# A change to a kernel

A Trainium2 kernel in raw Bass. Each change is traced through the code before it is run; then its result is given, and at the end why.

## The inputs

The reference program's inputs, by name, type and shape:

~~~text
L0_attn_x: float32 [32, 256, 128]
L0_attn_ln_w: float32 [128]
L0_attn_ln_b: float32 [128]
L0_attn_wq: float32 [16, 128, 8]
L0_attn_wk: float32 [16, 128, 8]
L0_attn_wv: float32 [16, 128, 8]
L0_attn_wo: float32 [128, 128]
L0_ffn_W: float32 [128, 128]
L0_ffn_b: float32 [128]
L0_ffn_lora_down: float32 [4, 100]
L0_ffn_lora_up: float32 [50, 4]
L0_ffn_down_aux: float32 [100, 128]
L0_ffn_up_aux: float32 [128, 50]
~~~

## The kernel

This version passes the check below. Parts that the changes do not touch are left out, as marked.

~~~python
from contextlib import ExitStack
import concourse.bass as bass
from concourse import mybir
F32 = mybir.dt.float32
BF16 = mybir.dt.bfloat16
ALU = mybir.AluOpType
ACT = mybir.ActivationFunctionType
P = 128
BATCHES, SEQ, D = 32, 256, 128
HEADS = 16
HD = D // HEADS
NB = SEQ // P
PARTS = 3
PART_ROWS = PARTS * HD
SPLIT_ROWS = PARTS * PART_ROWS
MAX_PARTS = 2
SCORE_ROWS = SPLIT_ROWS + MAX_PARTS
GROUP = 4
GROUPS = HEADS // GROUP
HALF = HEADS // 2
VW = P // GROUP
PW = SEQ + P
EPS = 1e-5
SCALE = float(HD) ** -0.5
LOWEST = -3.0e38
RING = 3
FIRST, LAST = -3, BATCHES + 2
LOOP_FROM = 4
LOOP_TO = LOOP_FROM + (BATCHES - 4 - LOOP_FROM) // RING * RING
RANK, DDIM, UDIM = 4, 100, 50
class Iteration:
    def __init__(self, eng, base, u, cache):
        self.eng, self.base, self.u, self.cache = eng, base, u, cache
        self.static = isinstance(base, int)
    def runs(self, offset):
        return not self.static or 0 <= self.base + self.u + offset < BATCHES
    def batch(self, offset):
        return self.base + (self.u + offset)
    def ring(self, offset):
        return ((self.base if self.static else LOOP_FROM) + self.u + offset) % RING
    def done(self, offset, per=1):
        c = self.u + offset + 1
        if self.static:
            return max(0, per * (self.base + c))
        if (c, per) not in self.cache:
            self.cache[c, per] = self.eng.snap((self.base + c) * per if per > 1 else self.base + c)
        return self.cache[c, per]
def iterate(eng, step):
    for it in range(FIRST, LOOP_FROM):
        step(Iteration(eng, it, 0, {}))
    with eng.Fori(LOOP_FROM, LOOP_TO - RING + 1, RING) as base:
        cache = {}
        for u in range(RING):
            step(Iteration(eng, base, u, cache))
    for it in range(LOOP_TO, LAST + 1):
        step(Iteration(eng, it, 0, {}))
def build(nc, x, ln_w, ln_b, wq, wk, wv, wo, w_t, bias, down_t, up_t, down_aux, up_aux_t, out):
    with ExitStack() as ctx:
        def sb(name, shape, dt=F32):
            return ctx.enter_context(nc.sbuf_tensor(name, shape, dt))
        def sem(name):
            return ctx.enter_context(nc.semaphore(name))
        def sems(name, n):
            return [sem(f"{name}{i}") for i in range(n)]
        max_bank = [ctx.enter_context(nc.psum_tensor(f"max_bank{i}", [P, 512], F32)) for i in range(2)]
        score_bank = [ctx.enter_context(nc.psum_tensor(f"score_bank{i}", [P, 512], F32)) for i in range(2)]
        pv_bank = [ctx.enter_context(nc.psum_tensor(f"pv_bank{i}", [P, 512], F32)) for i in range(2)]
        bank6 = ctx.enter_context(nc.psum_tensor("bank6", [P, 512], F32))
        bank7 = ctx.enter_context(nc.psum_tensor("bank7", [P, 512], F32))
        ident = sb("ident", [P, P])
# ... lines 71 to 73 left out
        wq_s, wk_s, wv_s, wo_s = (sb(n, [P, D]) for n in ("wq_s", "wk_s", "wv_s", "wo_s"))
        wf_s = sb("wf_s", [P, D])
# ... lines 76 to 83 left out
        xa = sb("xa", [P, NB, D])
        power = sb("power", [P, NB])
        st1, mv1, ve1, rs1 = sb("st1", [P, NB, 6]), sb("mv1", [P, NB, 2]), sb("ve1", [P, NB]), sb("rs1", [P, NB])
        xhat = sb("xhat", [P, NB, D])
        yT = sb("yT", [P, SEQ])
# ... lines 89 to 95 left out
        mT = [sb(f"mT{i}", [MAX_PARTS * HALF, SEQ], BF16) for i in range(2)]
        probs = sb("probs", [P, HEADS, 2 * SEQ])
        pv_s = [sb(f"pv_s{i}", [P, SEQ]) for i in range(2)]
        rden = sb("rden", [P, NB, GROUP])
        attn = sb("attn", [P, NB, D])
        attnT = sb("attnT", [P, SEQ])
        xr = sb("xr", [P, NB, D])
        z = sb("z", [P, NB, D])
        st2, mv2, ve2, rs2 = sb("st2", [P, NB, 6]), sb("mv2", [P, NB, 2]), sb("ve2", [P, NB]), sb("rs2", [P, NB])
        nm2 = sb("nm2", [P, NB])
        x1 = sb("x1", [P, NB, D])
        x1b = sb("x1b", [P, NB, D])
        x1T = sb("x1T", [P, SEQ])
        f = sb("f", [P, NB, D])
        st3, mv3, ve3, rs3 = sb("st3", [P, NB, 6]), sb("mv3", [P, NB, 2]), sb("ve3", [P, NB]), sb("rs3", [P, NB])
        y = sb("y", [P, NB, D])
        q_rows = nc.dram_tensor("q_rows", [(PART_ROWS + MAX_PARTS) * HEADS, SEQ], BF16).ap()
        k_rows = nc.dram_tensor("k_rows", [(2 * PARTS - 1) * P, SEQ], BF16).ap()
# ... lines 114 to 117 left out
        s_low = sem("low_rank_product")
        s_lowc = sem("low_rank_copied")
        s_xa, s_xr, s_st = sem("xa_loaded"), sem("xr_loaded"), sem("y_stored")
        s_ve1, s_ve2, s_ve3 = (sem(f"variance_plus_eps{i}") for i in (1, 2, 3))
        s_stat1, s_mv1, s_rs1, s_xhat = sem("stats1"), sem("mean_var1"), sem("rstd1"), sem("xhat_ready")
        s_xT, s_yT = sem("xT_in_bank6"), sem("yT_ready")
        s_qk, s_p1, s_rest, s_p2, s_p3 = (sem("qk_in_bank6"), sem("parts1_ready"), sem("rest_ready"),
# ... lines 125 to 127 left out
        s_v, s_vx = sem("v_in_bank6"), sem("v_ext_ready")
        s_mscore, s_mread = sems("max_scores_in_bank_h", HEADS), sems("row_max_of_h", HEADS)
        s_mp1, s_mp2 = sems("max_part1_", 2), sems("max_part2_", 2)
        s_mTp, s_mT = sems("maxT_in_bank", 2), sems("maxT_ready", 2)
        s_mrow = sems("max_rows_loaded", 2)
        s_score, s_exp = sems("scores_in_bank_h", HEADS), sems("exp_of_h", HEADS)
        s_mask = sems("probs_masked_group", GROUPS)
        s_pv, s_pvs = sems("pv_in_bank_group", GROUPS), sems("pv_copied_group", GROUPS)
        s_ot, s_rden, s_norm = sems("pvT_in_bank7_group", GROUPS), sems("rden_group", GROUPS), sems("attn_group", GROUPS)
        s_aT, s_aTs = sem("attnT_in_bank7"), sem("attnT_ready")
        s_wo, s_z = sem("out_in_bank7"), sem("z_ready")
        s_stat2, s_mv2, s_rs2, s_nm2, s_x1 = sem("stats2"), sem("mean_var2"), sem("rstd2"), sem("shift2"), sem("x1_ready")
        s_x1b, s_x1T, s_x1Ts = sem("x1_plus_bias"), sem("x1T_in_bank6"), sem("x1T_ready")
        s_ff, s_f = sem("linear_in_bank6"), sem("f_ready")
        s_stat3, s_mv3, s_rs3, s_y = sem("stats3"), sem("mean_var3"), sem("rstd3"), sem("y_ready")
        weights = [(wq_s, wq), (wk_s, wk), (wv_s, wv), (wo_s, wo), (w_raw, w_t), (lnw_s, ln_w), (lnb_s, ln_b),
                   (bias_row, bias), (down_s, down_t), (up_s, up_t), (daux_s, down_aux), (uaux_s, up_aux_t)]
        N_W = 16 * len(weights)
        N_CONST = 7
        EXPAND = 16 * 2 * PARTS
        STORES = 16 * 3
        MAX_ROWS = 16 * MAX_PARTS
        s_passed = {e: sem(f"waits_passed_{e}") for e in ("sp", "pool", "dve")}
        def alone(eng, name):
            eng.sem_inc(s_passed[name], 1)
        block = ctx.enter_context(nc.Block())
        def rows(dram, batch):
            return dram[bass.ds(batch, 1), :, :].rearrange("o (n p) d -> p (o n) d", p=P)
        @block.sync
        def _(sp):
# ... lines 158 to 182 left out
            def step(it):
                if it.runs(0):
                    max_rows(it, 1, 0)
                if it.runs(-3):
                    sp.wait_ge(s_y, it.done(-3))
                    sp.dma_start(rows(out, it.batch(-3)), y[:, :, :]).then_inc(s_st, 16)
                if it.runs(2):
                    sp.wait_ge(s_expand, it.done(1, EXPAND))
                    alone(sp, "sp")
                    sp.wait_ge(s_p3, it.done(2))
                    store_parts(it)
                    sp.wait_ge(s_score[HEADS - 1], it.done(-1))
                    alone(sp, "sp")
                    sp.wait_ge(s_stored, it.done(2, STORES))
                    expand(it)
                if it.runs(1):
                    max_rows(it, 0, 1)
                if it.runs(4):
                    sp.wait_ge(s_xhat, it.done(3))
                    sp.dma_start(xa[:, :, :], rows(x, it.batch(4))).then_inc(s_xa, 16)
                if it.runs(0):
                    sp.wait_ge(s_z, it.done(-1))
                    sp.dma_start(xr[:, :, :], rows(x, it.batch(0))).then_inc(s_xr, 16)
            iterate(sp, step)
            sp.wait_ge(s_st, 16 * BATCHES)
        @block.gpsimd
        def _(pool):
# ... lines 210 to 222 left out
            def split_max(it, half, offset):
                pool.wait_ge(s_mread[half * HALF + HALF - 1], it.done(offset))
                pool.wait_ge(s_mTp[half], it.done(offset - 1))
                alone(pool, "pool")
                pool.tensor_copy(mpart[half][:, :, 0, :], rowmax[half][:, :, :]).then_inc(s_mp1[half], 1)
                pool.wait_ge(s_mp1[half], it.done(offset))
                pool.tensor_tensor(mpart[half][:, :, 1, :], rowmax[half][:, :, :], mpart[half][:, :, 0, :],
                                   ALU.subtract).then_inc(s_mp2[half], 1)
            def mask(it, group, offset):
                for h in range(GROUP * group, GROUP * group + GROUP):
                    pool.wait_ge(s_exp[h], it.done(offset))
                alone(pool, "pool")
                t = probs[:, GROUP * group:GROUP * group + GROUP, :].rearrange("p h (c s) -> p (h c) s", s=SEQ)[:, :, 0:P]
                pool.affine_select(out=t, in_=t, compare_op=ALU.is_ge, fill=0.0, base=0,
                                   pattern=[[0, GROUP * NB], [1, P]], channel_multiplier=-1)\
                    .then_inc(s_mask[group], 1)
            def rstd(it, ve, rs, added, signal, offset):
                pool.wait_ge(added, it.done(offset))
                pool.tensor_tensor(rs[:, :], ve[:, :], power[:, :], ALU.pow).then_inc(signal, 1)
            def normalise(it, source, stats, scale, target, ready, offset):
                for n in range(NB):
                    ins = pool.tensor_scalar(target[:, n, :], source[:, n, :], stats[:, n, 0:1], scale[:, n:n + 1],
                                             ALU.subtract, ALU.mult)
                ins.then_inc(ready, 1)
            def step(it):
                if it.runs(0):
                    split_max(it, 1, 0)
                if it.runs(-1):
                    mask(it, GROUPS - 1, -1)
                if it.runs(-2):
                    rstd(it, ve2, rs2, s_ve2, s_rs2, -2)
                if it.runs(-3):
                    rstd(it, ve3, rs3, s_ve3, s_rs3, -3)
                    pool.wait_ge(s_rs3, it.done(-3))
                    pool.wait_ge(s_st, it.done(-4, 16))
                    alone(pool, "pool")
                    normalise(it, f, mv3, rs3, y, s_y, -3)
                if it.runs(0):
                    mask(it, 0, 0)
                if it.runs(2):
                    pool.wait_ge(s_p2, it.done(2))
                    pool.tensor_tensor(parts[:, 2, :, :], rest[:, :, :], parts[:, 1, :, :],
                                       ALU.subtract).then_inc(s_p3, 1)
                if it.runs(-2):
                    pool.wait_ge(s_x1, it.done(-2))
                    pool.wait_ge(s_f, it.done(-3))
                    pool.tensor_tensor(x1b[:, :, :], x1[:, :, :],
                                       bias_s[:, :].rearrange("p (o d) -> p o d", o=1).to_broadcast([P, NB, D]),
                                       ALU.add).then_inc(s_x1b, 1)
                if it.runs(1):
                    split_max(it, 0, 1)
                if it.runs(0):
                    mask(it, 1, 0)
                if it.runs(3):
                    rstd(it, ve1, rs1, s_ve1, s_rs1, 3)
                    pool.wait_ge(s_rs1, it.done(3))
                    pool.wait_ge(s_xT, it.done(2))
                    alone(pool, "pool")
                    normalise(it, xa, mv1, rs1, xhat, s_xhat, 3)
                if it.runs(0):
                    mask(it, 2, 0)
            iterate(pool, step)
        @block.scalar
        def _(act):
            def bank6_and_7(it, h):
# ... lines 288 to 291 left out
                        .then_inc(s_yT, 1)
                if h == 1 and it.runs(-1):
                    copy_pv(it, 2, -1)
                if h == 6 and it.runs(-2):
                    act.wait_ge(s_rs2, it.done(-2))
                    act.wait_ge(s_nm2, it.done(-2))
                    act.wait_ge(s_x1T, it.done(-3))
                    act.wait_ge(s_x1b, it.done(-3))
                    for n in range(NB):
                        ins = act.activation(x1[:, n, :], z[:, n, :], ACT.Identity, bias=nm2[:, n:n + 1],
                                             scale=rs2[:, n:n + 1])
                    ins.then_inc(s_x1, 1)
                if h == 3 and it.runs(2):
                    act.wait_ge(s_qk, it.done(2))
                    act.wait_ge(s_stored, it.done(1, STORES))
                    act.activation(parts[:, 0, :, :], bank6[:, :].rearrange("p (a s) -> p a s", a=2), ACT.Copy)\
                        .then_inc(s_p1, 1)
                if h == 4 and it.runs(0):
                    copy_maxT(it, 1, 0, bank7)
                if h == 5 and it.runs(-1):
                    copy_pv(it, 3, -1)
                if h == 5 and it.runs(2):
                    act.wait_ge(s_rest, it.done(2))
                    act.activation(parts[:, 1, :, :], rest[:, :, :], ACT.Copy).then_inc(s_p2, 1)
                if h == 6 and it.runs(2):
                    act.wait_ge(s_v, it.done(2))
                    act.wait_ge(s_pv[GROUPS - 1], it.done(-1))
                    act.wait_ge(s_const2, 2)
                    act.activation(v_ext[it.ring(2)][:, :, :, 0:HD],
                                   bank6[:, 0:SEQ].rearrange("p (n h e) -> p n h e", n=NB, h=HEADS), ACT.Copy)\
                        .then_inc(s_vx, 1)
                if h == 9 and it.runs(-2):
                    act.wait_ge(s_x1T, it.done(-2))
                    act.wait_ge(s_ff, it.done(-3))
                    act.activation(x1T[:, :], bank6[:, 0:SEQ], ACT.Copy).then_inc(s_x1Ts, 1)
                if h == 9 and it.runs(0):
                    copy_pv(it, 0, 0)
                if h == 10 and it.runs(-1):
                    act.wait_ge(s_aT, it.done(-1))
                    act.wait_ge(s_wo, it.done(-2))
                    act.activation(attnT[:, :], bank7[:, 0:SEQ], ACT.Copy).then_inc(s_aTs, 1)
                if h == 12 and it.runs(1):
                    copy_maxT(it, 0, 1, bank6)
                if h == 13 and it.runs(0):
                    copy_pv(it, 1, 0)
            def copy_pv(it, group, offset):
                act.wait_ge(s_pv[group], it.done(offset))
                act.wait_ge(s_ot[(group + 2) % GROUPS], it.done(offset if group >= 2 else offset - 1))
                act.activation(pv_s[group % 2][:, :], pv_bank[group % 2][:, 0:SEQ], ACT.Copy)\
                    .then_inc(s_pvs[group], 1)
            def copy_maxT(it, half, offset, bank):
                act.wait_ge(s_mTp[half], it.done(offset))
                act.wait_ge(s_mrow[half], it.done(offset - 1, MAX_ROWS))
                act.activation(mT[half][:, :], bank[:, :].bitcast(BF16)[0:MAX_PARTS * HALF, 0:SEQ], ACT.Copy)\
                    .then_inc(s_mT[half], 1)
            def step(it):
                for h in range(HEADS):
                    if it.runs(0):
                        act.wait_ge(s_score[h], it.done(0))
                        act.wait_ge(s_pv[h // GROUP], it.done(-1))
                        act.activation(probs[:, h, 0:PW], score_bank[h % 2][:, 0:PW], ACT.Exp, scale=SCALE)\
                            .then_inc(s_exp[h], 1)
                    bank6_and_7(it, h)
# ... lines 355 to 357 left out
        def _(dve):
# ... lines 359 to 377 left out
            def stats(source, st, signal):
                for n in range(NB):
                    ins = dve.bn_stats(st[:, n, :], source[:, n, :])
                ins.then_inc(signal, 1)
            def aggregate(st, mv, signal):
                for n in range(NB):
                    ins = dve.bn_aggr(mv[:, n, :], st[:, n, :])
                ins.then_inc(signal, 1)
            def add_eps(mv, ve, signal):
                dve.tensor_scalar(ve[:, :], mv[:, :, 1:2].rearrange("p n o -> p (n o)"), EPS, None, ALU.add)\
                    .then_inc(signal, 1)
            def pvT():
                return bank7[:, 0:SEQ].rearrange("p (n g w) -> p n g w", n=NB, g=GROUP)
            def reciprocal(it, group, offset):
                dve.wait_ge(s_ot[group], it.done(offset))
                dve.reciprocal(rden[:, :, :], pvT()[:, :, :, HD]).then_inc(s_rden[group], 1)
            def divide(it, group, offset):
                dve.wait_ge(s_rden[group], it.done(offset))
                if group == 0:
                    dve.wait_ge(s_aT, it.done(offset - 1))
                o = attn[:, :, group * GROUP * HD:(group + 1) * GROUP * HD].rearrange("p n (g e) -> p n g e", g=GROUP)
                dve.tensor_tensor(o, pvT()[:, :, :, 0:HD],
                                  rden[:, :, :].rearrange("p n (g o) -> p n g o", o=1).to_broadcast([P, NB, GROUP, HD]),
                                  ALU.mult).then_inc(s_norm[group], 1)
            NORMS = {6: (2, -1), 8: (3, -1), 12: (0, 0), 0: (1, -1)}
            def side(it, h):
                if h == 0 and it.runs(-2):
                    dve.wait_ge(s_stat2, it.done(-2))
                    alone(dve, "dve")
                    aggregate(st2, mv2, s_mv2)
                if h == 1 and it.runs(-3):
                    dve.wait_ge(s_mv3, it.done(-3))
                    add_eps(mv3, ve3, s_ve3)
                if h == 1 and it.runs(-2):
                    dve.wait_ge(s_mv2, it.done(-2))
                    add_eps(mv2, ve2, s_ve2)
                if h == 4 and it.runs(-2):
                    dve.wait_ge(s_rs2, it.done(-2))
                    dve.scalar_tensor_tensor(out=nm2[:, :], in0=mv2[:, :, 0:1].rearrange("p n o -> p (n o)"), scalar=-1.0,
                                             in1=rs2[:, :], op0=ALU.mult, op1=ALU.mult).then_inc(s_nm2, 1)
                if h == 4 and it.runs(2):
                    dve.wait_ge(s_p1, it.done(2))
                    dve.wait_ge(s_p3, it.done(1))
                    dve.tensor_tensor(rest[:, :, :], bank6[:, :].rearrange("p (a s) -> p a s", a=2),
                                      parts[:, 0, :, :], ALU.subtract).then_inc(s_rest, 1)
                if h == 8 and it.runs(3):
                    dve.wait_ge(s_xa, it.done(3, 16))
                    stats(xa, st1, s_stat1)
                if h == 9 and it.runs(3):
                    dve.wait_ge(s_stat1, it.done(3))
                    alone(dve, "dve")
                    aggregate(st1, mv1, s_mv1)
                if h == 10 and it.runs(3):
                    dve.wait_ge(s_mv1, it.done(3))
                    add_eps(mv1, ve1, s_ve1)
                if h == 14 and it.runs(-2):
                    dve.wait_ge(s_ff, it.done(-2))
                    dve.wait_ge(s_x1b, it.done(-2))
                    dve.wait_ge(s_y, it.done(-3))
                    dve.tensor_tensor(f[:, :, :], bank6[:, 0:SEQ].rearrange("p (n d) -> p n d", n=NB), x1b[:, :, :],
                                      ALU.add).then_inc(s_f, 1)
                if h == 15 and it.runs(-2):
                    dve.wait_ge(s_f, it.done(-2))
                    stats(f, st3, s_stat3)
                if h == 14 and it.runs(-1):
                    dve.wait_ge(s_wo, it.done(-1))
                    dve.wait_ge(s_xr, it.done(-1, 16))
                    dve.wait_ge(s_x1, it.done(-2))
                    dve.scalar_tensor_tensor(out=z[:, :, :], in0=xr[:, :, :], scalar=2.0,
                                             in1=bank7[:, 0:SEQ].rearrange("p (n d) -> p n d", n=NB),
                                             op0=ALU.mult, op1=ALU.add).then_inc(s_z, 1)
                if h == 0 and it.runs(-3):
                    dve.wait_ge(s_stat3, it.done(-3))
                    alone(dve, "dve")
                    aggregate(st3, mv3, s_mv3)
                if h == 15 and it.runs(-1):
                    dve.wait_ge(s_z, it.done(-1))
                    stats(z, st2, s_stat2)
            def step(it):
                for h in range(HEADS):
                    group, offset = NORMS.get(h, (None, 0))
                    if group is not None and it.runs(offset):
                        reciprocal(it, group, offset)
                    if it.runs(1):
                        half, c = h // HALF, h % HALF
                        dve.wait_ge(s_mscore[h], it.done(1))
                        if c == 0:
                            dve.wait_ge(s_mp2[half], it.done(0))
                        alone(dve, "dve")
                        for n, (a, b) in enumerate(((0, P), (P, PW))):
                            ins = dve.tensor_tensor_reduce(max_bank[h % 2][:, a:b], max_bank[h % 2][:, a:b],
                                                           causal[:, SEQ - (b - a):SEQ], 1.0, LOWEST, ALU.add, ALU.max,
                                                           rowmax[half][:, n, c:c + 1])
                        ins.then_inc(s_mread[h], 1)
                    if group is not None and it.runs(offset):
                        divide(it, group, offset)
                    side(it, h)
            iterate(dve, step)
        @block.tensor
        def _(pe):
# ... lines 478 to 506 left out
            def pv(it, group, offset, n):
                r = it.ring(offset)
                if n == 0:
                    pe.wait_ge(s_mask[group], it.done(offset))
                    pe.wait_ge(s_pvs[(group + 2) % GROUPS], it.done(offset if group >= 2 else offset - 1))
                    if group == 0:
                        pe.wait_ge(s_vx, it.done(offset))
                for g in range(GROUP):
# ... lines 515 to 518 left out
                                    start=(n == 0), stop=(n == NB - 1), skip_group_check=True)
                if n == NB - 1:
                    ins.then_inc(s_pv[group], 1)
            def transpose2(bank, source, signal):
                for n in range(NB):
                    ins = pe.transpose(bank[:, n * P:n * P + P], source(n), ident[:, :])
                ins.then_inc(signal, 1)
            def pv_transpose(it, group, offset):
                pe.wait_ge(s_pvs[group], it.done(offset))
                transpose2(bank7, lambda n: pv_s[group % 2][:, n * P:n * P + P], s_ot[group])
            def max_transpose(it, half, offset, bank):
                pe.wait_ge(s_mp2[half], it.done(offset))
                for n in range(NB):
                    ins = pe.transpose(bank[:, :].bitcast(BF16)[0:MAX_PARTS * HALF, n * P:n * P + P],
                                       mpart[half][:, n, :, :].rearrange("p a h -> p (a h)"), ident_b[:, :])
                ins.then_inc(s_mTp[half], 1)
            def in_bank6(it, h):
                if h == 0 and it.runs(2):
                    pe.wait_ge(s_f, it.done(-3))
                    pe.wait_ge(s_mT[0], it.done(0))
                    pe.wait_ge(s_vx, it.done(1))
                    pe.wait_ge(s_xhat, it.done(2))
                    transpose2(bank6, lambda n: xhat[:, n, :], s_xT)
                if h == 2 and it.runs(2):
                    pe.wait_ge(s_yT, it.done(2))
                    pe.matmul(bank6[:, 0:SEQ], wq_s[:, :], yT[:, :], start=True, stop=True)
                    pe.matmul(bank6[:, SEQ:2 * SEQ], wk_s[:, :], yT[:, :], start=True, stop=True).then_inc(s_qk, 1)
                if h == 5 and it.runs(2):
                    pe.wait_ge(s_rest, it.done(2))
                    for n in range(NB):
                        ins = pe.matmul(bank6[:, n * D:n * D + D], yT[:, n * P:n * P + P], wv_s[:, :],
                                        start=True, stop=True)
                    ins.then_inc(s_v, 1)
                if h == 8 and it.runs(-2):
                    if it.runs(2):
                        pe.wait_ge(s_vx, it.done(2))
                    else:
                        pe.wait_ge(s_mT[0], min(it.done(0), BATCHES))
                        pe.wait_ge(s_vx, BATCHES)
                        pe.wait_ge(s_f, it.done(-3))
                    pe.wait_ge(s_x1, it.done(-2))
                    transpose2(bank6, lambda n: x1[:, n, :], s_x1T)
                if h == 11 and it.runs(1):
                    pe.wait_ge(s_vx, it.done(2) if it.runs(2) else BATCHES)
                    pe.wait_ge(s_x1Ts, it.done(-2))
                    max_transpose(it, 0, 1, bank6)
                if h == 13 and it.runs(-2):
                    pe.wait_ge(s_mT[0], it.done(1) if it.runs(1) else BATCHES)
                    pe.wait_ge(s_x1Ts, it.done(-2))
                    for n in range(NB):
                        ins = pe.matmul(bank6[:, n * D:n * D + D], x1T[:, n * P:n * P + P], wf_s[:, :],
                                        start=True, stop=True)
                    ins.then_inc(s_ff, 1)
            def in_bank7(it, h):
                if h == 3 and it.runs(0):
                    pe.wait_ge(s_norm[1], it.done(-1))
                    max_transpose(it, 1, 0, bank7)
                if h == 5 and it.runs(-1):
                    pe.wait_ge(s_norm[1], it.done(-1))
                    pe.wait_ge(s_mT[1], it.done(0) if it.runs(0) else BATCHES)
                    pv_transpose(it, 2, -1)
                if h == 7 and it.runs(-1):
                    pe.wait_ge(s_norm[2], it.done(-1))
                    pv_transpose(it, 3, -1)
                if h == 9 and it.runs(-1):
                    pe.wait_ge(s_norm[3], it.done(-1))
                    transpose2(bank7, lambda n: attn[:, n, :], s_aT)
                if h == 11 and it.runs(0):
                    pe.wait_ge(s_mT[1], it.done(0))
                    pe.wait_ge(s_aTs, it.done(-1))
                    pv_transpose(it, 0, 0)
                if h == 13 and it.runs(-1):
                    pe.wait_ge(s_norm[0], it.done(0) if it.runs(0) else BATCHES)
                    pe.wait_ge(s_aTs, it.done(-1))
                    for n in range(NB):
                        ins = pe.matmul(bank7[:, n * D:n * D + D], attnT[:, n * P:n * P + P], wo_s[:, :],
                                        start=True, stop=True)
                    ins.then_inc(s_wo, 1)
                if h == 15 and it.runs(0):
                    pe.wait_ge(s_norm[0], it.done(0))
                    pe.wait_ge(s_z, it.done(-1))
                    pv_transpose(it, 1, 0)
            PVS = {3: (3, -1, 0), 4: (3, -1, 1), 7: (0, 0, 0), 8: (0, 0, 1), 11: (1, 0, 0), 12: (1, 0, 1),
                   15: (2, 0, 0), 0: (2, -1, 1)}
            def step(it):
                for h in range(HEADS):
                    if it.runs(1):
                        max_scores(it, h)
                    if it.runs(0):
                        scores(it, h)
                    if h in PVS:
                        group, offset, n = PVS[h]
                        if it.runs(offset):
                            pv(it, group, offset, n)
                    in_bank6(it, h)
                    in_bank7(it, h)
            iterate(pe, step)
def kernel(**inputs):
# ... lines 617 to 640 left out
    args = [nc.dram_tensor(k, a.shape, mybir.dt.from_np(a.dtype), kind="ExternalInput").ap() for k, a in arrays.items()]
    out = nc.dram_tensor("out", (BATCHES, SEQ, D), F32, kind="ExternalOutput").ap()
# ... lines 643 to 646 left out
~~~

## The check

Each version is built for the chip and then run in the instruction-level simulator with its race detector on. The run must end, and the outputs must be finite and agree with the reference within bounds. A version can fail by a data race, a semaphore race, a deadlock, NaN or inf, wrong values, a read of memory that it has not written, or a refusal by the build. The simulator fills memory that was never written with NaN and refuses most reads of bytes that still belong to an earlier tile.

## Change 1, to the kernel above

~~~diff
--- before.py
+++ after.py
@@ -41,7 +41,7 @@
     def done(self, offset, per=1):
         c = self.u + offset + 1
         if self.static:
-            return max(0, per * (self.base + c))
+            return per * min(max(0, self.base + c), BATCHES)
         if (c, per) not in self.cache:
             self.cache[c, per] = self.eng.snap((self.base + c) * per if per > 1 else self.base + c)
         return self.cache[c, per]
@@ -96,13 +96,13 @@
         mT = [sb(f"mT{i}", [MAX_PARTS * HALF, SEQ], BF16) for i in range(2)]
         probs = sb("probs", [P, HEADS, 2 * SEQ])
         pv_s = [sb(f"pv_s{i}", [P, SEQ]) for i in range(2)]
-        rden = sb("rden", [P, NB, GROUP])
+        rden = [sb(f"rden{i}", [P, NB, GROUP]) for i in range(2)]
         attn = sb("attn", [P, NB, D])
         attnT = sb("attnT", [P, SEQ])
         xr = sb("xr", [P, NB, D])
         z = sb("z", [P, NB, D])
         st2, mv2, ve2, rs2 = sb("st2", [P, NB, 6]), sb("mv2", [P, NB, 2]), sb("ve2", [P, NB]), sb("rs2", [P, NB])
-        nm2 = sb("nm2", [P, NB])
+        nm2, nm3 = sb("nm2", [P, NB]), sb("nm3", [P, NB])
         x1 = sb("x1", [P, NB, D])
         x1b = sb("x1b", [P, NB, D])
         x1T = sb("x1T", [P, SEQ])
@@ -118,6 +118,7 @@
         s_low = sem("low_rank_product")
         s_lowc = sem("low_rank_copied")
         s_xa, s_xr, s_st = sem("xa_loaded"), sem("xr_loaded"), sem("y_stored")
+        s_nm3 = sem("shift3")
         s_ve1, s_ve2, s_ve3 = (sem(f"variance_plus_eps{i}") for i in (1, 2, 3))
         s_stat1, s_mv1, s_rs1, s_xhat = sem("stats1"), sem("mean_var1"), sem("rstd1"), sem("xhat_ready")
         s_xT, s_yT = sem("xT_in_bank6"), sem("yT_ready")
@@ -133,7 +134,7 @@
         s_score, s_exp = sems("scores_in_bank_h", HEADS), sems("exp_of_h", HEADS)
         s_mask = sems("probs_masked_group", GROUPS)
         s_pv, s_pvs = sems("pv_in_bank_group", GROUPS), sems("pv_copied_group", GROUPS)
-        s_ot, s_rden, s_norm = sems("pvT_in_bank7_group", GROUPS), sems("rden_group", GROUPS), sems("attn_group", GROUPS)
+        s_ot, s_rden, s_norm = sems("pvT_in_bank_group", GROUPS), sems("rden_group", GROUPS), sems("attn_group", GROUPS)
         s_aT, s_aTs = sem("attnT_in_bank7"), sem("attnT_ready")
         s_wo, s_z = sem("out_in_bank7"), sem("z_ready")
         s_stat2, s_mv2, s_rs2, s_nm2, s_x1 = sem("stats2"), sem("mean_var2"), sem("rstd2"), sem("shift2"), sem("x1_ready")
@@ -183,9 +184,6 @@
             def step(it):
                 if it.runs(0):
                     max_rows(it, 1, 0)
-                if it.runs(-3):
-                    sp.wait_ge(s_y, it.done(-3))
-                    sp.dma_start(rows(out, it.batch(-3)), y[:, :, :]).then_inc(s_st, 16)
                 if it.runs(2):
                     sp.wait_ge(s_expand, it.done(1, EXPAND))
                     alone(sp, "sp")
@@ -203,6 +201,9 @@
                 if it.runs(0):
                     sp.wait_ge(s_z, it.done(-1))
                     sp.dma_start(xr[:, :, :], rows(x, it.batch(0))).then_inc(s_xr, 16)
+                if it.runs(-3):
+                    sp.wait_ge(s_y, it.done(-3))
+                    sp.dma_start(rows(out, it.batch(-3)), y[:, :, :]).then_inc(s_st, 16)
             iterate(sp, step)
             sp.wait_ge(s_st, 16 * BATCHES)
         @block.gpsimd
@@ -239,11 +240,6 @@
             def rstd(it, ve, rs, added, signal, offset):
                 pool.wait_ge(added, it.done(offset))
                 pool.tensor_tensor(rs[:, :], ve[:, :], power[:, :], ALU.pow).then_inc(signal, 1)
-            def normalise(it, source, stats, scale, target, ready, offset):
-                for n in range(NB):
-                    ins = pool.tensor_scalar(target[:, n, :], source[:, n, :], stats[:, n, 0:1], scale[:, n:n + 1],
-                                             ALU.subtract, ALU.mult)
-                ins.then_inc(ready, 1)
             def step(it):
                 if it.runs(0):
                     split_max(it, 1, 0)
@@ -251,36 +247,36 @@
                     mask(it, GROUPS - 1, -1)
                 if it.runs(-2):
                     rstd(it, ve2, rs2, s_ve2, s_rs2, -2)
-                if it.runs(-3):
-                    rstd(it, ve3, rs3, s_ve3, s_rs3, -3)
-                    pool.wait_ge(s_rs3, it.done(-3))
-                    pool.wait_ge(s_st, it.done(-4, 16))
-                    alone(pool, "pool")
-                    normalise(it, f, mv3, rs3, y, s_y, -3)
                 if it.runs(0):
                     mask(it, 0, 0)
                 if it.runs(2):
                     pool.wait_ge(s_p2, it.done(2))
                     pool.tensor_tensor(parts[:, 2, :, :], rest[:, :, :], parts[:, 1, :, :],
                                        ALU.subtract).then_inc(s_p3, 1)
+                if it.runs(1):
+                    split_max(it, 0, 1)
+                if it.runs(0):
+                    mask(it, 1, 0)
+                if it.runs(-3):
+                    rstd(it, ve3, rs3, s_ve3, s_rs3, -3)
+                if it.runs(3):
+                    rstd(it, ve1, rs1, s_ve1, s_rs1, 3)
                 if it.runs(-2):
                     pool.wait_ge(s_x1, it.done(-2))
                     pool.wait_ge(s_f, it.done(-3))
                     pool.tensor_tensor(x1b[:, :, :], x1[:, :, :],
                                        bias_s[:, :].rearrange("p (o d) -> p o d", o=1).to_broadcast([P, NB, D]),
                                        ALU.add).then_inc(s_x1b, 1)
-                if it.runs(1):
-                    split_max(it, 0, 1)
                 if it.runs(0):
-                    mask(it, 1, 0)
+                    mask(it, 2, 0)
                 if it.runs(3):
-                    rstd(it, ve1, rs1, s_ve1, s_rs1, 3)
                     pool.wait_ge(s_rs1, it.done(3))
                     pool.wait_ge(s_xT, it.done(2))
                     alone(pool, "pool")
-                    normalise(it, xa, mv1, rs1, xhat, s_xhat, 3)
-                if it.runs(0):
-                    mask(it, 2, 0)
+                    for n in range(NB):
+                        ins = pool.tensor_scalar(xhat[:, n, :], xa[:, n, :], mv1[:, n, 0:1], rs1[:, n:n + 1],
+                                                 ALU.subtract, ALU.mult)
+                    ins.then_inc(s_xhat, 1)
             iterate(pool, step)
         @block.scalar
         def _(act):
@@ -292,8 +288,7 @@
                         .then_inc(s_yT, 1)
                 if h == 1 and it.runs(-1):
                     copy_pv(it, 2, -1)
-                if h == 6 and it.runs(-2):
-                    act.wait_ge(s_rs2, it.done(-2))
+                if h == 7 and it.runs(-2):
                     act.wait_ge(s_nm2, it.done(-2))
                     act.wait_ge(s_x1T, it.done(-3))
                     act.wait_ge(s_x1b, it.done(-3))
@@ -301,39 +296,46 @@
                         ins = act.activation(x1[:, n, :], z[:, n, :], ACT.Identity, bias=nm2[:, n:n + 1],
                                              scale=rs2[:, n:n + 1])
                     ins.then_inc(s_x1, 1)
-                if h == 3 and it.runs(2):
+                if h == 4 and it.runs(2):
                     act.wait_ge(s_qk, it.done(2))
                     act.wait_ge(s_stored, it.done(1, STORES))
                     act.activation(parts[:, 0, :, :], bank6[:, :].rearrange("p (a s) -> p a s", a=2), ACT.Copy)\
                         .then_inc(s_p1, 1)
-                if h == 4 and it.runs(0):
+                if h == 3 and it.runs(0):
                     copy_maxT(it, 1, 0, bank7)
                 if h == 5 and it.runs(-1):
                     copy_pv(it, 3, -1)
-                if h == 5 and it.runs(2):
+                if h == 6 and it.runs(2):
                     act.wait_ge(s_rest, it.done(2))
                     act.activation(parts[:, 1, :, :], rest[:, :, :], ACT.Copy).then_inc(s_p2, 1)
-                if h == 6 and it.runs(2):
+                if h == 8 and it.runs(2):
                     act.wait_ge(s_v, it.done(2))
                     act.wait_ge(s_pv[GROUPS - 1], it.done(-1))
                     act.wait_ge(s_const2, 2)
                     act.activation(v_ext[it.ring(2)][:, :, :, 0:HD],
                                    bank6[:, 0:SEQ].rearrange("p (n h e) -> p n h e", n=NB, h=HEADS), ACT.Copy)\
                         .then_inc(s_vx, 1)
-                if h == 9 and it.runs(-2):
+                if h == 14 and it.runs(-2):
                     act.wait_ge(s_x1T, it.done(-2))
                     act.wait_ge(s_ff, it.done(-3))
                     act.activation(x1T[:, :], bank6[:, 0:SEQ], ACT.Copy).then_inc(s_x1Ts, 1)
                 if h == 9 and it.runs(0):
                     copy_pv(it, 0, 0)
-                if h == 10 and it.runs(-1):
+                if h == 12 and it.runs(-1):
                     act.wait_ge(s_aT, it.done(-1))
                     act.wait_ge(s_wo, it.done(-2))
                     act.activation(attnT[:, :], bank7[:, 0:SEQ], ACT.Copy).then_inc(s_aTs, 1)
-                if h == 12 and it.runs(1):
+                if h == 11 and it.runs(1):
                     copy_maxT(it, 0, 1, bank6)
                 if h == 13 and it.runs(0):
                     copy_pv(it, 1, 0)
+                if h == 15 and it.runs(-3):
+                    act.wait_ge(s_nm3, it.done(-3))
+                    act.wait_ge(s_st, it.done(-4, 16))
+                    for n in range(NB):
+                        ins = act.activation(y[:, n, :], f[:, n, :], ACT.Identity, bias=nm3[:, n:n + 1],
+                                             scale=rs3[:, n:n + 1])
+                    ins.then_inc(s_y, 1)
             def copy_pv(it, group, offset):
                 act.wait_ge(s_pv[group], it.done(offset))
                 act.wait_ge(s_ot[(group + 2) % GROUPS], it.done(offset if group >= 2 else offset - 1))
@@ -386,40 +388,68 @@
             def add_eps(mv, ve, signal):
                 dve.tensor_scalar(ve[:, :], mv[:, :, 1:2].rearrange("p n o -> p (n o)"), EPS, None, ALU.add)\
                     .then_inc(signal, 1)
-            def pvT():
-                return bank7[:, 0:SEQ].rearrange("p (n g w) -> p n g w", n=NB, g=GROUP)
+            def pvT(group):
+                return pv_bank[group % 2][:, SEQ:2 * SEQ].rearrange("p (n g w) -> p n g w", n=NB, g=GROUP)
             def reciprocal(it, group, offset):
                 dve.wait_ge(s_ot[group], it.done(offset))
-                dve.reciprocal(rden[:, :, :], pvT()[:, :, :, HD]).then_inc(s_rden[group], 1)
+                dve.reciprocal(rden[group % 2][:, :, :], pvT(group)[:, :, :, HD]).then_inc(s_rden[group], 1)
             def divide(it, group, offset):
                 dve.wait_ge(s_rden[group], it.done(offset))
                 if group == 0:
                     dve.wait_ge(s_aT, it.done(offset - 1))
                 o = attn[:, :, group * GROUP * HD:(group + 1) * GROUP * HD].rearrange("p n (g e) -> p n g e", g=GROUP)
-                dve.tensor_tensor(o, pvT()[:, :, :, 0:HD],
-                                  rden[:, :, :].rearrange("p n (g o) -> p n g o", o=1).to_broadcast([P, NB, GROUP, HD]),
+                dve.tensor_tensor(o, pvT(group)[:, :, :, 0:HD],
+                                  rden[group % 2][:, :, :].rearrange("p n (g o) -> p n g o", o=1).to_broadcast([P, NB, GROUP, HD]),
                                   ALU.mult).then_inc(s_norm[group], 1)
-            NORMS = {6: (2, -1), 8: (3, -1), 12: (0, 0), 0: (1, -1)}
+            NORMS = {4: (2, -1), 8: (3, -1), 12: (0, 0), 0: (1, -1)}
+            def shift(mv, rs, nm, signal):
+                dve.scalar_tensor_tensor(out=nm[:, :], in0=mv[:, :, 0:1].rearrange("p n o -> p (n o)"), scalar=-1.0,
+                                         in1=rs[:, :], op0=ALU.mult, op1=ALU.mult).then_inc(signal, 1)
             def side(it, h):
+                if h == 15 and it.runs(-1):
+                    dve.wait_ge(s_wo, it.done(-1))
+                    dve.wait_ge(s_xr, it.done(-1, 16))
+                    dve.wait_ge(s_x1, it.done(-2))
+                    dve.scalar_tensor_tensor(out=z[:, :, :], in0=xr[:, :, :], scalar=2.0,
+                                             in1=bank7[:, 0:SEQ].rearrange("p (n d) -> p n d", n=NB),
+                                             op0=ALU.mult, op1=ALU.add).then_inc(s_z, 1)
                 if h == 0 and it.runs(-2):
+                    dve.wait_ge(s_z, it.done(-2))
+                    stats(z, st2, s_stat2)
+                if h == 1 and it.runs(-2):
                     dve.wait_ge(s_stat2, it.done(-2))
                     alone(dve, "dve")
                     aggregate(st2, mv2, s_mv2)
-                if h == 1 and it.runs(-3):
-                    dve.wait_ge(s_mv3, it.done(-3))
-                    add_eps(mv3, ve3, s_ve3)
-                if h == 1 and it.runs(-2):
+                if h == 2 and it.runs(-2):
                     dve.wait_ge(s_mv2, it.done(-2))
                     add_eps(mv2, ve2, s_ve2)
-                if h == 4 and it.runs(-2):
+                if h == 5 and it.runs(-2):
                     dve.wait_ge(s_rs2, it.done(-2))
-                    dve.scalar_tensor_tensor(out=nm2[:, :], in0=mv2[:, :, 0:1].rearrange("p n o -> p (n o)"), scalar=-1.0,
-                                             in1=rs2[:, :], op0=ALU.mult, op1=ALU.mult).then_inc(s_nm2, 1)
-                if h == 4 and it.runs(2):
+                    shift(mv2, rs2, nm2, s_nm2)
+                if h == 5 and it.runs(2):
                     dve.wait_ge(s_p1, it.done(2))
                     dve.wait_ge(s_p3, it.done(1))
                     dve.tensor_tensor(rest[:, :, :], bank6[:, :].rearrange("p (a s) -> p a s", a=2),
                                       parts[:, 0, :, :], ALU.subtract).then_inc(s_rest, 1)
+                if h == 7 and it.runs(-3):
+                    dve.wait_ge(s_ff, it.done(-3))
+                    dve.wait_ge(s_x1b, it.done(-3))
+                    dve.wait_ge(s_y, it.done(-4))
+                    dve.tensor_tensor(f[:, :, :], bank7[:, 0:SEQ].rearrange("p (n d) -> p n d", n=NB), x1b[:, :, :],
+                                      ALU.add).then_inc(s_f, 1)
+                if h == 9 and it.runs(-3):
+                    dve.wait_ge(s_f, it.done(-3))
+                    stats(f, st3, s_stat3)
+                if h == 10 and it.runs(-3):
+                    dve.wait_ge(s_stat3, it.done(-3))
+                    alone(dve, "dve")
+                    aggregate(st3, mv3, s_mv3)
+                if h == 11 and it.runs(-3):
+                    dve.wait_ge(s_mv3, it.done(-3))
+                    add_eps(mv3, ve3, s_ve3)
+                if h == 14 and it.runs(-3):
+                    dve.wait_ge(s_rs3, it.done(-3))
+                    shift(mv3, rs3, nm3, s_nm3)
                 if h == 8 and it.runs(3):
                     dve.wait_ge(s_xa, it.done(3, 16))
                     stats(xa, st1, s_stat1)
@@ -430,29 +460,6 @@
                 if h == 10 and it.runs(3):
                     dve.wait_ge(s_mv1, it.done(3))
                     add_eps(mv1, ve1, s_ve1)
-                if h == 14 and it.runs(-2):
-                    dve.wait_ge(s_ff, it.done(-2))
-                    dve.wait_ge(s_x1b, it.done(-2))
-                    dve.wait_ge(s_y, it.done(-3))
-                    dve.tensor_tensor(f[:, :, :], bank6[:, 0:SEQ].rearrange("p (n d) -> p n d", n=NB), x1b[:, :, :],
-                                      ALU.add).then_inc(s_f, 1)
-                if h == 15 and it.runs(-2):
-                    dve.wait_ge(s_f, it.done(-2))
-                    stats(f, st3, s_stat3)
-                if h == 14 and it.runs(-1):
-                    dve.wait_ge(s_wo, it.done(-1))
-                    dve.wait_ge(s_xr, it.done(-1, 16))
-                    dve.wait_ge(s_x1, it.done(-2))
-                    dve.scalar_tensor_tensor(out=z[:, :, :], in0=xr[:, :, :], scalar=2.0,
-                                             in1=bank7[:, 0:SEQ].rearrange("p (n d) -> p n d", n=NB),
-                                             op0=ALU.mult, op1=ALU.add).then_inc(s_z, 1)
-                if h == 0 and it.runs(-3):
-                    dve.wait_ge(s_stat3, it.done(-3))
-                    alone(dve, "dve")
-                    aggregate(st3, mv3, s_mv3)
-                if h == 15 and it.runs(-1):
-                    dve.wait_ge(s_z, it.done(-1))
-                    stats(z, st2, s_stat2)
             def step(it):
                 for h in range(HEADS):
                     group, offset = NORMS.get(h, (None, 0))
@@ -508,7 +515,7 @@
                 r = it.ring(offset)
                 if n == 0:
                     pe.wait_ge(s_mask[group], it.done(offset))
-                    pe.wait_ge(s_pvs[(group + 2) % GROUPS], it.done(offset if group >= 2 else offset - 1))
+                    pe.wait_ge(s_norm[(group + 2) % GROUPS], it.done(offset if group >= 2 else offset - 1))
                     if group == 0:
                         pe.wait_ge(s_vx, it.done(offset))
                 for g in range(GROUP):
@@ -519,87 +526,70 @@
                                     start=(n == 0), stop=(n == NB - 1), skip_group_check=True)
                 if n == NB - 1:
                     ins.then_inc(s_pv[group], 1)
-            def transpose2(bank, source, signal):
+            def transpose2(bank, source, signal, at=0):
                 for n in range(NB):
-                    ins = pe.transpose(bank[:, n * P:n * P + P], source(n), ident[:, :])
+                    ins = pe.transpose(bank[:, at + n * P:at + n * P + P], source(n), ident[:, :])
                 ins.then_inc(signal, 1)
             def pv_transpose(it, group, offset):
                 pe.wait_ge(s_pvs[group], it.done(offset))
-                transpose2(bank7, lambda n: pv_s[group % 2][:, n * P:n * P + P], s_ot[group])
+                transpose2(pv_bank[group % 2], lambda n: pv_s[group % 2][:, n * P:n * P + P], s_ot[group], at=SEQ)
             def max_transpose(it, half, offset, bank):
                 pe.wait_ge(s_mp2[half], it.done(offset))
                 for n in range(NB):
                     ins = pe.transpose(bank[:, :].bitcast(BF16)[0:MAX_PARTS * HALF, n * P:n * P + P],
                                        mpart[half][:, n, :, :].rearrange("p a h -> p (a h)"), ident_b[:, :])
                 ins.then_inc(s_mTp[half], 1)
+            def linear(bank, source, weight, signal):
+                for n in range(NB):
+                    ins = pe.matmul(bank[:, n * D:n * D + D], source[:, n * P:n * P + P], weight[:, :],
+                                    start=True, stop=True)
+                ins.then_inc(signal, 1)
             def in_bank6(it, h):
                 if h == 0 and it.runs(2):
-                    pe.wait_ge(s_f, it.done(-3))
+                    pe.wait_ge(s_vx, it.done(1))
                     pe.wait_ge(s_mT[0], it.done(0))
-                    pe.wait_ge(s_vx, it.done(1))
+                    pe.wait_ge(s_x1Ts, it.done(-3))
                     pe.wait_ge(s_xhat, it.done(2))
                     transpose2(bank6, lambda n: xhat[:, n, :], s_xT)
-                if h == 2 and it.runs(2):
+                if h == 3 and it.runs(2):
                     pe.wait_ge(s_yT, it.done(2))
                     pe.matmul(bank6[:, 0:SEQ], wq_s[:, :], yT[:, :], start=True, stop=True)
                     pe.matmul(bank6[:, SEQ:2 * SEQ], wk_s[:, :], yT[:, :], start=True, stop=True).then_inc(s_qk, 1)
-                if h == 5 and it.runs(2):
+                if h == 7 and it.runs(2):
                     pe.wait_ge(s_rest, it.done(2))
-                    for n in range(NB):
-                        ins = pe.matmul(bank6[:, n * D:n * D + D], yT[:, n * P:n * P + P], wv_s[:, :],
-                                        start=True, stop=True)
-                    ins.then_inc(s_v, 1)
-                if h == 8 and it.runs(-2):
-                    if it.runs(2):
-                        pe.wait_ge(s_vx, it.done(2))
-                    else:
-                        pe.wait_ge(s_mT[0], min(it.done(0), BATCHES))
-                        pe.wait_ge(s_vx, BATCHES)
-                        pe.wait_ge(s_f, it.done(-3))
-                    pe.wait_ge(s_x1, it.done(-2))
-                    transpose2(bank6, lambda n: x1[:, n, :], s_x1T)
-                if h == 11 and it.runs(1):
-                    pe.wait_ge(s_vx, it.done(2) if it.runs(2) else BATCHES)
-                    pe.wait_ge(s_x1Ts, it.done(-2))
+                    linear(bank6, yT, wv_s, s_v)
+                if h == 10 and it.runs(1):
+                    pe.wait_ge(s_vx, it.done(2))
+                    pe.wait_ge(s_x1Ts, it.done(-3))
                     max_transpose(it, 0, 1, bank6)
                 if h == 13 and it.runs(-2):
-                    pe.wait_ge(s_mT[0], it.done(1) if it.runs(1) else BATCHES)
-                    pe.wait_ge(s_x1Ts, it.done(-2))
-                    for n in range(NB):
-                        ins = pe.matmul(bank6[:, n * D:n * D + D], x1T[:, n * P:n * P + P], wf_s[:, :],
-                                        start=True, stop=True)
-                    ins.then_inc(s_ff, 1)
+                    pe.wait_ge(s_vx, it.done(2))
+                    pe.wait_ge(s_mT[0], it.done(1))
+                    pe.wait_ge(s_x1, it.done(-2))
+                    pe.wait_ge(s_x1Ts, it.done(-3))
+                    transpose2(bank6, lambda n: x1[:, n, :], s_x1T)
             def in_bank7(it, h):
-                if h == 3 and it.runs(0):
-                    pe.wait_ge(s_norm[1], it.done(-1))
+                if h == 2 and it.runs(0):
+                    pe.wait_ge(s_z, it.done(-2))
                     max_transpose(it, 1, 0, bank7)
-                if h == 5 and it.runs(-1):
-                    pe.wait_ge(s_norm[1], it.done(-1))
-                    pe.wait_ge(s_mT[1], it.done(0) if it.runs(0) else BATCHES)
-                    pv_transpose(it, 2, -1)
-                if h == 7 and it.runs(-1):
-                    pe.wait_ge(s_norm[2], it.done(-1))
-                    pv_transpose(it, 3, -1)
-                if h == 9 and it.runs(-1):
+                if h == 5 and it.runs(-3):
+                    pe.wait_ge(s_mT[1], it.done(0))
+                    pe.wait_ge(s_z, it.done(-2))
+                    pe.wait_ge(s_f, it.done(-4))
+                    pe.wait_ge(s_x1Ts, it.done(-3))
+                    linear(bank7, x1T, wf_s, s_ff)
+                if h == 10 and it.runs(-1):
+                    pe.wait_ge(s_mT[1], it.done(0))
+                    pe.wait_ge(s_z, it.done(-2))
+                    pe.wait_ge(s_f, it.done(-3))
                     pe.wait_ge(s_norm[3], it.done(-1))
                     transpose2(bank7, lambda n: attn[:, n, :], s_aT)
-                if h == 11 and it.runs(0):
-                    pe.wait_ge(s_mT[1], it.done(0))
+                if h == 13 and it.runs(-1):
                     pe.wait_ge(s_aTs, it.done(-1))
-                    pv_transpose(it, 0, 0)
-                if h == 13 and it.runs(-1):
-                    pe.wait_ge(s_norm[0], it.done(0) if it.runs(0) else BATCHES)
-                    pe.wait_ge(s_aTs, it.done(-1))
-                    for n in range(NB):
-                        ins = pe.matmul(bank7[:, n * D:n * D + D], attnT[:, n * P:n * P + P], wo_s[:, :],
-                                        start=True, stop=True)
-                    ins.then_inc(s_wo, 1)
-                if h == 15 and it.runs(0):
-                    pe.wait_ge(s_norm[0], it.done(0))
-                    pe.wait_ge(s_z, it.done(-1))
-                    pv_transpose(it, 1, 0)
+                    linear(bank7, attnT, wo_s, s_wo)
             PVS = {3: (3, -1, 0), 4: (3, -1, 1), 7: (0, 0, 0), 8: (0, 0, 1), 11: (1, 0, 0), 12: (1, 0, 1),
                    15: (2, 0, 0), 0: (2, -1, 1)}
+            PVTS = {7: (3, -1), 11: (0, 0), 15: (1, 0), 3: (2, -1)}
             def step(it):
                 for h in range(HEADS):
                     if it.runs(1):
@@ -610,6 +600,10 @@
                         group, offset, n = PVS[h]
                         if it.runs(offset):
                             pv(it, group, offset, n)
+                    if h in PVTS:
+                        group, offset = PVTS[h]
+                        if it.runs(offset):
+                            pv_transpose(it, group, offset)
                     in_bank6(it, h)
                     in_bank7(it, h)
             iterate(pe, step)
~~~

### Trace

1. Hunks in order.
 - `done`: static counts are clamped to [0, BATCHES].
 - `rden` becomes two buffers; `nm3` and `s_nm3` are new.
 - SP: the `y` store moves to the end of its step.
 - Pool: `rstd3` moves after `mask(it, 1, 0)`; the f normalisation leaves; `x1b` and `xhat` move later.
 - ACT: x1 h6→7, parts0 3→4, maxT1 4→3, parts1 5→6, v_ext 6→8, x1T 9→14, attnT 10→12, maxT0 12→11; `y` is new at h15.
 - DVE: `pvT` reads `pv_bank[group % 2][:, SEQ:2*SEQ]`; `NORMS` group 2 moves to h4; z, stats, f and shifts are re-timed; f reads bank7.
 - PE: `pv` waits on `s_norm`; pv transposes go to the pv banks through `PVTS`; x1's linear goes to bank7; the bank6 and bank7 schedules are new.

2. Clamp. LOOP_TO = 4 + 24//3*3 = 28, so dynamic iterations are 4 to 27 and their largest printed done(2) is 30. At it=30, `s_vx` done(2) would be 33; it becomes 32, the total. At it=34, `s_mT[1]` done(0) becomes 32. At it=-3, done(-4) is 0. Nothing printed waits above its total.

3. pv banks: does a transpose clear an open accumulation? The Trainium skill's PSUM page says `first_mm` clears bits of the whole bank on the quadrants written, so the upper half matters. At h3 `pv` opens group 3 in bank 1 and the transpose of group 2 goes to bank 0; h4 closes group 3. At h7 group 0 opens in bank 0 and group 3 is transposed in bank 1. At h11 they are bank 1 and bank 0; at h15 bank 0 and bank 1, and h0 closes group 2. No transpose falls between n=0 and n=1 in the same bank.

4. Can two engines meet in a pv bank? ACT copies the lower half and raises `s_pvs`; `pv_transpose` waits for it; DVE waits `s_ot`; the next group of that parity waits `s_norm[(group + 2) % GROUPS]`. For group 0 at it=1 this is norm[2] done(-1)=1, batch 0, divided by DVE at h4 of it=1, before PE's h7. Group 2 at h15 needs norm[0] done(0), from DVE h12. Group 3 at h3 needs norm[1] done(-1), from DVE h0. Group 1 at h11 needs norm[3] done(-1), from h8. PE, ACT and DVE take turns.

5. `rden[group % 2]`: the reciprocal of g waits `s_ot[g]`, which follows `pv` g, which waited for the divide of g+2, the previous reader. `pv_s` keeps its `s_ot` wait.

6. `attn` before its transpose at h10: PE waits only `s_norm[3]`. At it=32, h7's `pv(0,0)` does not run, so norm[2] is not separately waited on by PE. Divide 2 (h4) precedes divide 3 (h8) on DVE, and the skill's PSUM page gives VectorE's queue as strict FIFO; divide 3's increment comes on its completion after divide 2, with several instructions between. Norm[0] and norm[1] were waited for at h15 and h3.

7. Bank6 order is xT h0, qk h3, v h7, maxT0 h10, x1T h13. xT waits vx done(1), mT[0] done(0), x1Ts done(-3): at it=5 counts 7, 6, 3, all left by it=4 (ACT h8, h11, h14). qk waits yT; v waits `s_rest`, behind p1, so both readers are out. maxT0 waits vx done(2). x1T waits mT[0] done(1). At it=33 the last x1T sees 32 and 32. The yT copy's own lines are left out.

8. Bank7 order is maxT1 h2, linear h5, attn h10, wo h13. maxT1 waits z done(-2), the z read at DVE h15 of the step before. Linear waits mT[1] done(0), z done(-2), f done(-4) and x1Ts done(-3); at it=3 these are 4, 2, 0, 1. The attn transpose waits f done(-3), DVE h7, and mT[1], which covers it=1 and 2 when linear is absent. wo waits aTs. At it=34 linear runs for batch 31 with z=32, f=31, x1Ts=32. Every reader is waited for.

9. Small buffers. ACT dropped `s_rs2`, but `s_nm2` comes from a DVE shift that waited `s_rs2`. `rs2` is rewritten by Pool after its x1b, which waited `s_x1`; `nm2` is rewritten after that new rs2. `nm3` and `rs3`: f at h7 waits y done(-4), so ACT's previous `y` has read them before DVE h11 raises `s_ve3` for the next rstd or DVE h14 rewrites `nm3`. `x1b` is rewritten after `s_f` done(-3); x1T after `s_ff` done(-3); `x1` after x1T and x1b done(-3); `y` after `s_st` done(-4,16); `z` after x1 done(-2), its stats having been waited for at h1. `xhat` waits xT done(2), and the xa reload waits xhat.

10. Is there a cycle, on a middle trip it=10? PE h2 needs mp2[1], Pool's first work. Pool's rstd2 needs DVE h2; nm2 at DVE h5 then feeds ACT h7. PE h3 qk → ACT h4 → DVE h5 rest → ACT h6 and PE h7 v → ACT h8. Pool's p3 follows p2, then `split_max(it, 0, 1)` with mread[7] feeds PE h10, then ACT h11. PE h5 linear needs ACT h3; DVE h7 f follows; h9, h10, h11 lead to Pool rstd3, which needs only DVE h11. Pool's mask 2 follows and serves PE h15. DVE h14 makes nm3, ACT h15 makes y, SP stores it.

11. Does Pool's rstd3 wait starve PE before DVE h11? DVE h11 needs mscore[11], issued at the top of PE h11. PE h11's own mask 1 comes before rstd3 on Pool. No arrow goes back. SP's later store waits on ACT h15; only next step's max rows half 1 follow, so half 1 of that step waits without a loop. The lines inside `scores`, `max_scores`, `max_rows`, `expand` are left out.

12. Drain: it=32 makes z 31; it=33 stats, x1 and x1T; it=34 linear, f, rstd3, y and store. The final `s_st` is 16·32.

13. Operands. z and f each take one PSUM and one SBUF tensor, within the skill's PSUM limit of one PSUM input on VectorE. Pool touches only SBUF. ACT's `y` has the form of x1's activation. `nm3` is first written by `shift` before `s_nm3`. `s_nm3` adds one semaphore; buffer growth is a few dozen bytes per partition.

14. Forecast. No fault survives. The riskiest new access is the transpose into the upper half of a pv bank next to accumulation; `pe.wait_ge(s_norm[(group + 2) % GROUPS], ...)` with the PVS/PVTS parity closes it. Left-out lines keep some doubt. A pass is expected.

Verdict before the run: it passes the check (chance of passing: 85 in 100).

### Result

The version passed the check.

## Why change 1 passed

A near version failed with a data race:

~~~text
PsumBankConflict: PSUM bank conflict (core 0): PE WRITE(bank7) and the earlier DVE READ(bank7) both use PSUM bank 7, partitions 0-31, and nothing orders them: the earlier instruction is DVE instruction #2946 and engine PE is only synchronized with DVE instructions through #2945.
Prior Instruction I-3528 : DVE TensorTensor wait:S[y_ready]>=30 out=[dt.float32@f_set:[[256, 128], [1, 256]]] in=[dt.float32@bank7_set:[[512, 128], [1, 256]], dt.float32@x1b_set:[[256, 128], [1, 256]]] op=AluOpType.add  update:S[f_ready]++1
[cut]
~~~

From that version to this one:

~~~diff
--- before.py
+++ after.py
@@ -576,4 +576,5 @@
                     pe.wait_ge(s_mT[1], it.done(0))
                     pe.wait_ge(s_z, it.done(-2))
+                    pe.wait_ge(s_f, it.done(-4))
                     pe.wait_ge(s_x1Ts, it.done(-3))
                     linear(bank7, x1T, wf_s, s_ff)
~~~

The easiest place to break is bank 7 in the drain. DVE reads the linear's result there for `f` at h7, and PE's next linear overwrites it at h5 of the following trip. While batches run, the attention transpose between them waits `pe.wait_ge(s_f, it.done(-3))`, so PE already knows that the read is over. That transpose last runs at it=32.

The message's DVE add waits `S[y_ready]>=30`; `it.done(-4)` is 30 at it=33, so it reads batch 30. The only later PE write to bank 7 is the linear at it=34, so it is likely the other party. Its waits for `s_mT[1]`, `s_z` and `s_x1Ts` all reach 32. The `s_x1Ts` chain runs through x1 back to the DVE shift at h5 of it=33, just before the add, which fits "only synchronized with DVE instructions through #2945".

The added `pe.wait_ge(s_f, it.done(-4))` asks for 31 at it=34, the count that this add raises. The rule comes from the message and the Trainium skill's PSUM page: two engines on one bank and quadrant need an ordering. The near version on a chip is not run.

The trace in hindsight. The forecast was right. Step 8 decided it: it lists the `s_f` wait of the linear and gets f=31 at it=34, exactly the ordering that the near version lacked. It did not note that the drain is where this wait alone holds, and step 14 named the pv banks as riskiest instead.

Step 11 is false in "only next step's max rows half 1 follow": every later SP transfer queues behind the store, starting with those rows.

The pass settles, for the simulator, the doubts over the left-out lines on which steps 7 and 11 rest (the yT copy, `scores`, `max_scores`, `max_rows`, `expand`).

To carry over. When a linear moves into a bank shared with other products, check the drain trips, where the neighbouring product that carried the reader's wait no longer runs, and find the wait that then orders the next write after the last read.
